# A change to a kernel

A Trainium2 kernel in raw Bass. Each change is traced through the code before it is run; then its result is given, and at the end why.

## The kernel

This version passes the check below. Parts that the changes do not touch are left out, as marked.

~~~python
import concourse.bass as bass
from concourse import mybir
from contextlib import ExitStack
def gnn_two_layer_kernel(nc: bass.Bass, A: dict, out: bass.AP, debug=False):
    F32 = mybir.dt.float32
    I32 = mybir.dt.int32
    BF16 = mybir.dt.bfloat16
    ALU = mybir.AluOpType
    ACT = mybir.ActivationFunctionType
    X_AXIS = mybir.AxisListType.X
    ds = bass.ds
    P = 128
    N, D = A["x"].shape
    E = A["src"].shape[0]
    H = A["edge_attr_8"].shape[1]
    DH = D // H
    NRBF = A["edge_attr_20"].shape[1]
    C = A["L1_gnn_W_in2f_s"].shape[0]
    FD = A["L0_gnn_W1"].shape[1]
    KT = D // P
    FT = FD // P
    NT = -(-N // P)
    NP = NT * P
    NH = NP // 2
    ROWS = [min(P, N - P * t) for t in range(NT)]
    TILE_PIECES = sum(1 + (r % 16 > 0) for r in ROWS)
# ... lines 27 to 46 stand in the diff
    LOG2 = 0.6931471805599453
    Y0 = (4.0 * 3.141592653589793) ** -0.5
    Y1 = (3.0 / (4.0 * 3.141592653589793)) ** 0.5
    RC = C ** -0.5
    R2F = (2 * C) ** -0.5
    NCOMP = 8
# ... lines 53 to 59 stand in the diff
            return ctx.enter_context(nc.sbuf_tensor(name, shape, dt))
        def dram(name, shape, dt=F32):
# ... lines 62 to 68 stand in the diff
            def carve(width, dt=F32, parts=P):
                words = width if dt != BF16 else width // 2
                a = tensor[0:parts, at[0]:at[0] + words]
                at[0] += words
                assert at[0] <= tensor.shape[1], (at[0], tensor.shape)
                return a if dt == F32 else a.bitcast(dt)
# ... lines 75 to 78 left out
        BIG = sb("BIG", [P, KT * NP + 2 * FT * D])
        HT, PART1, PART2 = BIG[:, 0:KT * NP], BIG[:, KT * NP:KT * NP + FT * D], BIG[:, KT * NP + FT * D:]
        ARENA = sb("ARENA", [P, FT * NP])
# ... lines 82 to 91 left out
        W1_PIECES, W2_PIECES = FD // D, 6
        carve = region(PART2[:, 0:PACK1_AT])
        raw0 = carve(2 * EC * H, parts=EP).rearrange("p (a c h) -> p a c h", a=2, h=H)
        raw_r = carve(EC * 3, parts=EP).rearrange("p (c i) -> p c i", i=3)
        rsq = carve(EC * 3, parts=EP).rearrange("p (c i) -> p c i", i=3)
        rnorm = carve(EC * 2, parts=EP).rearrange("p (a c) -> p a c", a=2)
# ... lines 98 to 124 stand in the diff
        xin, xin_t, xst = gelu_t[:, 0:4, :], gelu_t[:, 4:8, :], gelu_t[:, 8:12, :]
        assert C == P
        carve = region(HN)
        M = carve(2 * 2 * 9 * HF).rearrange("p (w u m f) -> p w u m f", w=2, u=2, m=9)
        carve = region(H0)
        xg = carve(4 * 2 * 4 * HF).rearrange("p (w u j f) -> p w u j f", w=4, u=2, j=4)
        hs = carve(2 * 2 * P).rearrange("p (w n) -> p w n", w=2)
        carve = region(PART2)
# ... lines 133 to 136 left out
        carve = region(ARENA)
        agg1 = carve(NT * NCOMP * C).rearrange("p (t m f) -> p t m f", t=NT, m=NCOMP)
        s_z = carve(NP)
        s_e = carve(NP)
# ... lines 141 to 169 stand in the diff
        ones = sb("ones", [P, P])
        tri = sb("tri", [P, P])
# ... lines 172 to 176 left out
        minus_pen = sb("minus_pen", [P, 1])
# ... lines 178 to 181 left out
        wf1 = sb("wf1", [NRBF, C])
        bf1 = sb("bf1", [C, 1])
        wf2 = sb("wf2", [P, 2, 4 * HF])
# ... lines 185 to 197 stand in the diff
            return PS[:, b:b + 2, :].rearrange("p b n -> p (b n)")
# ... lines 199 to 201 left out
        def pieces(rows):
            whole = rows - rows % 16
            return [(a, b) for a, b in ((0, whole), (whole, rows)) if a < b]
        sems = {}
        def S(name):
            if name not in sems:
                sems[name] = ctx.enter_context(nc.semaphore(name))
            return sems[name]
# ... lines 210 to 216 left out
        class LoopChain:
# ... lines 218 to 221 left out
            def __call__(self, ins):
                self.n += 1
                ins.then_inc(self.sem, 1)
                self.eng.wait_ge(self.sem, self.base + self.i * self.per + self.n)
            def mark(self, ins):
                self.n += 1
                ins.then_inc(self.sem, 1)
                return self.base + self.i * self.per + self.n
        def turns(eng, body, ring, n):
            def step(first, k, i):
# ... lines 232 to 244 stand in the diff
            return PS[:, 2 * j:2 * j + 2, 0:NH]
        def s_pair(u, j):
# ... lines 247 to 252 stand in the diff
        block = ctx.enter_context(nc.Block())
        @block.sync
        def _(sp):
            for j, name in enumerate(("dst", "src")):
                for a, b in pieces(EP):
                    sp.dma_start(keyi[a:b, j, :], A[name].rearrange("(p c) -> p c", p=EP)[a:b, :]).then_inc(S("ld_keys"), 16)
            for j, name in enumerate(("edge_attr_8", "edge_attr_8_n2")):
                for a, b in pieces(EP):
                    sp.dma_start(raw0[a:b, j, :, :],
                                 A[name].rearrange("(p c) h -> p c h", p=EP)[a:b, :, :]).then_inc(S("ld_bias"), 16)
            def fill(k):
# ... lines 264 to 299 left out
            sp.dma_start(WO[:, :, :], A["L0_gnn_Wo"].rearrange("(k p) n -> p k n", p=P)).then_inc(S("ld_wo"), 16)
            def reload(k):
                sp.wait_ge(S(f"scattered{k}"), 16 * EC)
                sp.dma_start(slots[k][:, :, :],
                             slots_dram[k][:, :].rearrange("(p c) w -> p c w", p=P)).then_inc(S(f"ld_slots{k}"), 16)
            reload(0)
            sp.wait_ge(S("st_v"), 16 * TILE_PIECES)
            for j, name in enumerate(("L0_gnn_bo", "L0_gnn_b2")):
                sp.dma_start(brow[:, j * D:(j + 1) * D], A[name].rearrange("(a n) -> a n", a=1).to_broadcast([P, D])
# ... lines 309 to 320 stand in the diff
                at = slice(f * W2_EARLY // W2_PIECES, (f + 1) * W2_EARLY // W2_PIECES)
                sp.dma_start(w2[:, at, :], w2_dram[:, at, :]).then_inc(S("ld_w2a"), 16)
            reload(1)
            sp.dma_start(w2[:, W2_EARLY:, :], w2_dram[:, W2_EARLY:, :]).then_inc(S("ld_w2b"), 16)
            for t in range(NT):
                sp.wait_ge(S("x_rows"), t + 1)
# ... lines 327 to 337 left out
        def _(pool):
# ... lines 339 to 341 left out
            pool.memset(slots0[:, :, 0:1], -1.0).then_inc(S("dummy"), 1)
            pool.memset(zer[:, :], 0.0).then_inc(S("consts"), 1)
            pool.memset(eps[:, :], EPS).then_inc(S("consts"), 1)
            pool.memset(ones[:, :], 1.0).then_inc(S("consts"), 1)
            link(pool.memset(ident[:, :], 0.0))
            pool.affine_select(out=ident[:, :], in_=ident[:, :], compare_op=ALU.not_equal, fill=1.0, base=0,
                               pattern=[[-1, P]], channel_multiplier=1).then_inc(S("consts"), 1)
            link(pool.memset(tri[:, :], 1.0))
            pool.affine_select(out=tri[:, :], in_=tri[:, :], compare_op=ALU.is_gt, fill=0.0, base=0,
# ... lines 351 to 358 stand in the diff
                for c in range(EC):
# ... lines 360 to 371 left out
            pool.affine_select(out=ident_b[:, :], in_=ident_b[:, :], compare_op=ALU.not_equal, fill=1.0, base=0,
                               pattern=[[-1, P]], channel_multiplier=1)
            for u in range(4):
# ... lines 375 to 386 stand in the diff
                pool.indirect_dma_start(out=logit[:, c, :], out_offset=None, in_=s_table[:, :],
                                        in_offset=bass.IndirectOffsetOnAxis(ap=gidx[:, 2, c:c + 1], axis=0)
                                        ).then_inc(S(f"s_in{k % 4}"), 16)
            pool.wait_ge(S("ld_b2rows"), 32)
# ... lines 391 to 397 stand in the diff
                                        in_offset=bass.IndirectOffsetOnAxis(ap=gidx[:, 0, c:c + 1], axis=0)
                                        ).then_inc(S(f"v_in{c % VR}"), 16)
            scatter_edges(1, W1)
            pool.wait_ge(S("slots_ready"), 2)
# ... lines 402 to 416 left out
        def _(act):
# ... lines 418 to 447 left out
            for n, b in enumerate(QK_ORDER):
                act.wait_ge(S("qk_mm"), n + 1)
                act.activation(qk_t[:, b, :].rearrange("p (a n) -> p a n", a=2),
# ... lines 451 to 479 stand in the diff
            for n, (what, t) in enumerate(WO_STEPS):
# ... lines 481 to 487 left out
                else:
                    for k in range(KT):
                        ins = act.activation(dst[:, k, :], block_t[:, k, :], ACT.Identity,
                                             scale=lnp[:, 2, k:k + 1], bias=lnp[:, 3, k:k + 1])
                ins.then_inc(S("tr_sb"), 1)
            for f in range(FT):
                act.wait_ge(S("w1_mm"), f + 1)
                act.activation(gelu_t[:, f, :].rearrange("p (a n) -> p a n", a=2),
                               PS[:, 4 + 2 * (f % 2):6 + 2 * (f % 2), 0:NH], ACT.Gelu,
                               bias=b1col[:, f:f + 1]).then_inc(S("gelu"), 1)
# ... lines 498 to 521 left out
            for half in range(2):
# ... lines 523 to 525 left out
                def filters_out(n, w):
                    act.wait_ge(S("w_mm"), n + base + 1)
                    act.wait_ge(S("m_done"), n + base + 1)
                    for u in range(2):
                        ins = act.activation(wcut[:, w, u, :, :].rearrange("p b f -> p (b f)"),
                                             PS[:, 5 + w, u * 4 * HF:(u + 1) * 4 * HF], ACT.Identity,
                                             scale=slots1[:, ds(n * 2 + u, 1), 2])
# ... lines 533 to 556 left out
            act.activation(s_e[:, :], s_t[:, :], ACT.Ln, bias=1.0).then_inc(S("s_ln"), 1)
        @block.vector
        def _(dve):
            link = Chain(dve, "dve_chain")
            for name in ("msg_done", "agg_mm", "m_done", "w_sb", "agg1_mm"):
                dve.sem_inc(S(name), 2)
            dve.wait_ge(S("consts"), 1)
            dve.wait_ge(S("ld_keys"), 32 * EDGE_PIECES)
# ... lines 565 to 576 stand in the diff
                dve.sem_inc(S("counts"), 1)
                if k == 0:
                    link(dve.tensor_copy(out=keyf[:, 1, :], in_=keyi[:, 1, :]))
# ... lines 580 to 617 stand in the diff
            dve.sem_inc(S("packed"), 1)
            dve.wait_ge(S("consts"), 7)
# ... lines 620 to 643 left out
            dve.wait_ge(S("ld_r"), 32 * EDGE_PIECES)
# ... lines 645 to 650 stand in the diff
            dve.wait_ge(S("rnorm_done"), 1)
# ... lines 652 to 655 left out
            dve.sem_inc(S("packed"), 1)
# ... lines 657 to 663 left out
            for t in range(NT):
                dve.wait_ge(S("v0_mm"), t + 1)
                if t >= 4:
                    dve.wait_ge(S("st_v"), 16 * 4)
# ... lines 668 to 679 stand in the diff
                dve.wait_ge(S(f"st_s{b}"), stored_s(max(range(b, SU, 3))))
# ... lines 681 to 699 stand in the diff
                lg = logit[:, 4 * k:4 * k + 4, :]
# ... lines 701 to 704 left out
                parts = [lg3[:, w, :, part * H:(part + 1) * H] for part in range(3)]
# ... lines 706 to 709 left out
                dve.tensor_copy(out=parts[2], in_=lg_rest).then_inc(S("split"), 1)
            def chunk_max(c):
                dve.wait_ge(S("mask_t"), c + 1)
# ... lines 713 to 746 stand in the diff
                    dve.wait_ge(S("agg_mm"), c + 3 - MR)
                dve.tensor_scalar(O[:, m, :], iota_n[:, :], local[:, 0, ds(c, 1)], None, ALU.is_equal
                                  ).then_inc(S("oh2_done"), 1)
                dve.wait_ge(S(f"v_in{v}"), i * 16 + 16)
                dve.tensor_tensor(out=msgs[:, m, :].rearrange("p (h d) -> p h d", h=H),
# ... lines 752 to 758 stand in the diff
                                          op0=ALU.is_equal, op1=ALU.add))
            link(dve.reciprocal(den[:, 0, :], den[:, 1, :]))
            for t in range(NT):
                dve.tensor_tensor(out=hn[:, t, :].rearrange("p (h d) -> p h d", h=H),
                                  in0=PS[:, t, :].rearrange("p (h d) -> p h d", h=H),
                                  in1=den[:, 0, t * H:(t + 1) * H].unsqueeze(2).to_broadcast([P, H, DH]),
                                  op=ALU.mult).then_inc(S("att_sb"), 1)
# ... lines 766 to 921 left out
            for t in range(NT):
# ... lines 923 to 928 left out
                dve.sem_inc(S("out_rows"), 1)
        @block.tensor
        def _(pe):
# ... lines 932 to 939 stand in the diff
                pe.wait_ge(S(ready), NT)
# ... lines 941 to 961 left out
            for u in range(SU):
                t, a = u // 2, u % 2
                for j in range(KT):
                    if u:
                        pe.wait_ge(S("s_sb") if j % 2 else S("s_sb_a"), 2 * (u - 1) + j // 2 + 1)
                    for z in range(2):
                        rows = slice(z * DH, (z + 1) * DH)
# ... lines 969 to 981 left out
            def transpose_quad(k):
                w = k % 2
# ... lines 984 to 1006 stand in the diff
            def load_tiles(c, n, key):
                _, tiles = nc.values_load_multi_w_load_instructions(
# ... lines 1009 to 1013 left out
            pe.wait_ge(S("edge_consts"), 1)
# ... lines 1015 to 1047 stand in the diff
                    load_tiles(c, VR, 0)
                tile = turn_tiles[v]
                pe.wait_ge(S("msg_done"), c + 3)
                pe.matmul(PS[:, ds(tile, 1), :].rearrange("p a n -> p (a n)"), O[:, m, :], msgs[:, m, :],
                          start=False, stop=False)
# ... lines 1053 to 1059 stand in the diff
                for k in range(KT):
# ... lines 1061 to 1141 left out
            pe.wait_ge(S("tiles"), 2)
# ... lines 1143 to 1219 left out
~~~

## The check

Each version is built for the chip and then run in the instruction-level simulator with its race detector on. The run must end, and the outputs must be finite and agree with the reference within bounds. A version can fail by a data race, a semaphore race, a deadlock, NaN or inf, wrong values, a read of memory that it has not written, or a refusal by the build. The simulator fills memory that was never written with NaN and refuses most reads of bytes that still belong to an earlier tile.

## Change 1, to the kernel above

~~~diff
--- before.py
+++ after.py
@@ -27,20 +27,25 @@
     EP = next(p for p in range(P, 0, -1) if E % p == 0)
     EC = E // EP
     EDGE_PIECES = 1 + (EP % 16 > 0)
-    CH = (E + NT * (P - 1)) // P
-    CH += -CH % 4
-    SLOTS = CH * P
+    TW = (P // 2, P)
+    NB = tuple(-(-N // w) for w in TW)
+    CHS = tuple((lambda n: n + -n % 4)((E + b * (P - 1)) // P) for b in NB)
+    CH0, CH = CHS
+    PAIRS = CH0 // 2
+    NBM = max(NB)
     W0 = 3 + H
     W1 = 6 + NRBF
     HF = C // 2
     G4 = 4
     GB = 3
-    QB = 21
+    QB = 15
+    MXB = -(-PAIRS // QB)
     QUADS = CH // 4
+    QUADS0 = CH0 // 4
     WARM = 20
     SU = 2 * NT
-    MR = 3
-    VR = 6
+    MR = 4
+    VR = 8
     ZB = CH // (G4 * GB)
     PENALTY = 1e30
     EPS = 1e-5
@@ -53,7 +58,7 @@
     COMP_SCALE = [Y0 * RC * R2F, Y1 * RC * R2F * 3 ** -0.5] + [Y0 * RC * R2F] * 3 + [Y1 * RC * R2F] * 3
     SL = 8
     SG = EC // SL
-    assert CH % VR == 0 and VR % MR == 0 and MR <= 4 and EC % (2 * SL) == 0 and CH % (G4 * GB) == 0 and CH % QB == 0 and CH % G4 == 0 and QB * 3 * H <= 512 and D == 4 * C
+    assert CH0 % VR == 0 and VR % MR == 0 and MR <= 4 and CH0 % 4 == 0 and CH % (G4 * GB) == 0 and CH % G4 == 0 and QB * 3 * H <= 512 and MXB <= 3 and D == 4 * C
     ctx = ExitStack()
     with ctx:
         def sb(name, shape, dt=F32):
@@ -62,7 +67,7 @@
             return nc.dram_tensor(name, shape, dt, kind="ExternalOutput" if debug else "Internal")
         s_table = dram("s_table", [N * N, H])
         v_table = dram("v_table", [N, D])
-        slots_dram = [dram("slots0_dram", [SLOTS, W0]), dram("slots1_dram", [SLOTS, W1])]
+        slots_dram = [dram("slots0_dram", [CH0 * P, W0]), dram("slots1_dram", [CH * P, W1])]
         x_table = [dram(f"x_table{h}", [N, 4 * HF]) for h in range(2)]
         def region(tensor):
             at = [0]
@@ -98,27 +103,27 @@
         pack = [carve(EC * W0, parts=EP).rearrange("p (c w) -> p c w", w=W0),
                 PART2[0:EP, PACK1_AT:].rearrange("p (c w) -> p c w", w=W1)]
         keyf = carve(2 * EC, parts=EP).rearrange("p (k c) -> p k c", k=2)
-        ge = carve((NT + 1) * EC, parts=EP).rearrange("p (t c) -> p t c", c=EC)
-        in_b = carve(NT * EC, parts=EP).rearrange("p (t c) -> p t c", c=EC)
-        cum = carve(NT * EC, parts=EP).rearrange("p (t c) -> p t c", c=EC)
+        ge = carve((NBM + 1) * EC, parts=EP).rearrange("p (t c) -> p t c", c=EC)
+        in_b = carve(NBM * EC, parts=EP).rearrange("p (t c) -> p t c", c=EC)
+        cum = carve(NBM * EC, parts=EP).rearrange("p (t c) -> p t c", c=EC)
         carve = region(PART2[:, 0:PACK1_AT])
-        OTb = carve(SLOTS, BF16)
+        OTb = carve(PAIRS * P, BF16)
         carve = region(ARENA)
         qk_t = carve(2 * KT * NP).rearrange("p (b n) -> p b n", b=2 * KT)
         s_buf = [carve(NH * H), carve(NH * H), HN[:, :]]
         vg = ARENA[:, 0:VR * D].rearrange("p (v n) -> p v n", v=VR)
         assert VR * D <= NT * D + 4 * D and NH * H == NT * D
         carve = region(ARENA[:, NT * D + 7 * D:NT * D + 10 * D])
-        one_hots = carve(2 * 4 * P, BF16).rearrange("p (w u n) -> p w u n", w=2, u=4)
-        pen = carve(2 * 4 * P, BF16).rearrange("p (w n) -> p w n", w=2)
+        one_hots = carve(2 * 2 * P, BF16).rearrange("p (w i n) -> p w i n", w=2, i=2)
+        pen = carve(2 * 2 * P, BF16).rearrange("p (w n) -> p w n", w=2)
         lg3 = carve(2 * 4 * 32, BF16).rearrange("p (w u k) -> p w u k", w=2, u=4)
         lg_t = carve(2 * P, BF16).rearrange("p (w n) -> p w n", w=2)
         lg_rest = carve(4 * H).rearrange("p (u h) -> p u h", u=4)
         msgs = ARENA[:, NT * D + 4 * D:NT * D + (4 + MR) * D].rearrange("p (m n) -> p m n", m=MR)
         v_st = PART1[:, KT * 3 * D:].rearrange("p (u n) -> p u n", u=4)
-        new_tile = ARENA[:, NT * D + 6 * D + 2 * H * P:][:, 0:2 * H * CH].rearrange("p (w n) -> p w n", w=2)
-        assert 2 * H * CH <= 4 * D
-        h_t = BIG[:, 0:SLOTS]
+        new_tile = ARENA[:, NT * D + 6 * D + 2 * H * P:][:, 0:2 * H * PAIRS].rearrange("p (w n) -> p w n", w=2)
+        assert 2 * H * PAIRS <= 4 * D
+        h_t = BIG[:, 0:CH * P]
         carve = region(HN)
         ft = carve(2 * G4 * P).rearrange("p (r n) -> p r n", r=2)
         zln = [carve(GB * G4 * P), H0[:, 0:GB * G4 * P]]
@@ -141,29 +146,39 @@
         s_t = carve(NP)
         v_t = carve(3 * NP).rearrange("p (i n) -> p i n", i=3)
         keyi = sb("keyi", [EP, 2, EC], I32)
-        zer = sb("zer", [P, CH])
-        small = sb("small", [P, 2, 4, NT])
-        small_i = sb("small_i", [P, 2, NT], I32)
-        start = sb("start", [P, 2, NT])
-        offs = sb("offs", [P, 2, NT])
+        zer = sb("zer", [P, CH0])
+        small = sb("small", [P, 2, 4, NBM])
+        small_i = sb("small_i", [P, 2, NBM], I32)
+        start = sb("start", [P, 2, NBM])
+        offs = sb("offs", [P, 2, NBM])
         pos = sb("pos", [EP, 2, EC], I32)
-        iota_c = sb("iota_c", [P, CH])
+        iota_c = sb("iota_c", [P, CH0])
+        iota_m = sb("iota_m", [P, CH0])
         iota_n = sb("iota_n", [P, P])
-        tilef = sb("tilef", [P, 2, CH])
-        tilei = sb("tilei", [P, 2, CH], I32)
-        slots0 = sb("slots0", [P, CH, W0])
+        tilef = sb("tilef", [P, 2, CH0])
+        tile_p = sb("tile_p", [P, CH0])
+        tilei = sb("tilei", [P, 2, CH0], I32)
+        slots0 = sb("slots0", [P, CH0, W0])
         slots1 = sb("slots1", [P, CH, W1])
         slots = [slots0, slots1]
-        local = sb("local", [P, 2, CH])
-        gidx = sb("gidx", [P, 3, CH], I32)
-        logit = sb("logit", [P, CH, H])
+        local = sb("local", [P, 2, CH0])
+        local_w = sb("local_w", [P, CH0])
+        gidx = sb("gidx", [P, 3, CH0], I32)
+        logit = sb("logit", [P, CH0, H])
         head_of = sb("head_of", [P, H], BF16)
-        pick = sb("pick", [P, H, P], BF16)
+        pick = sb("pick", [P, 2, H, P], BF16)
+        half_of = sb("half_of", [P, 2, 2], BF16)
+        head_half = sb("head_half", [P, 2, 2, H], BF16)
+        swap = sb("swap", [P, P])
+        apart = sb("apart", [P, 1])
         iota_b = sb("iota_b", [P, P], BF16)
         qk_bias = sb("qk_bias", [P, 2 * KT])
-        cmax = sb("cmax", [P, H, CH])
-        mc = sb("mc", [P, H, CH])
-        mc3 = sb("mc3", [P, CH, 3, H], BF16)
+        cmax_all = sb("cmax_all", [P, 4 * C])
+        cmax = cmax_all[:, 0:H * PAIRS].rearrange("p (h c) -> p h c", h=H)
+        mc_all = sb("mc_all", [P, 4 * C])
+        mc = mc_all[:, 0:H * PAIRS].rearrange("p (h c) -> p h c", h=H)
+        assert H * PAIRS <= 4 * C
+        mc3 = sb("mc3", [P, PAIRS, 3, H], BF16)
         O = sb("O", [P, 4, P])
         ident_b = sb("ident_b", [P, P], BF16)
         ident = sb("ident", [P, P])
@@ -185,13 +200,13 @@
         BROWS = 65
         bf2 = sb("bf2", [BROWS, 2, 4 * HF], BF16)
         ones_b = sb("ones_b", [BROWS, P], BF16)
-        wfr = mc[:, :, :].rearrange("p h c -> p (h c)")[:, 0:4 * C]
+        wfr = mc_all[:, :]
         zero_w = sb("zero_w", [P, 512], BF16)
         win = sb("win", [P, 2, C])
         w1sv = sb("w1sv", [P, 2, 2, C])
         w2sv = sb("w2sv", [P, 2, C])
-        bfraw = cmax[0:1, :, :].rearrange("p h c -> p (h c)")[:, 0:4 * C]
-        bf2_part = cmax[0:1, :, :].rearrange("p h c -> p (h c)").bitcast(BF16)[:, 0:4 * C]
+        bfraw = cmax_all[0:1, :]
+        bf2_part = cmax_all[0:1, :].bitcast(BF16)[:, 0:4 * C]
         bf2_rest = brow[0:1, 2 * D:2 * D + 4 * C]
         PS = ctx.enter_context(nc.psum_tensor("PS", [P, 8, 512], F32))
         def pair(b):
@@ -232,13 +247,13 @@
                 body(first + k, k % ring, i + k // ring)
             for k in range(n):
                 step(0, k, 0)
-            with eng.Fori(1, CH // n - 1) as j:
+            with eng.Fori(1, CH0 // n - 1) as j:
                 for k in range(n):
                     step(j * n, k, j * (n // ring))
             for k in range(n):
-                step(CH - n, k, (CH - n) // ring)
+                step(CH0 - n, k, (CH0 - n) // ring)
         def within(c, back=0, ahead=0):
-            return not isinstance(c, int) or (c - back >= 0 and c + ahead < CH)
+            return not isinstance(c, int) or (c - back >= 0 and c + ahead < CH0)
         QK_ORDER = [b for j in range(KT) for b in (j, KT + j)]
         QK_BANKS = (4, 6, 2)
         def s_psum(u, j):
@@ -247,6 +262,14 @@
             return s_buf[u % 3].rearrange("p (n h) -> p h n", h=H)[:, 2 * j:2 * j + 2, :]
         def stored_s(u):
             return 16 * sum(1 + (ROWS[w // 2] % 16 > 0) for w in range(u % 3, u + 1, 3))
+        def half_col(i, z):
+            return half_of[:, i, z:z + 1]
+        def mx_rows(n):
+            b, z = n // 2, n % 2
+            p0, p1 = QB * b, min(QB * (b + 1), PAIRS)
+            return logit[:, 2 * p0 + z:2 * p1:2, :]
+        def mx_banks(n):
+            return (6, 7, 4, 5, 2, 3)[n]
         WO_STEPS = [("att", 0), ("att", 1), ("att", 2), ("norm", 0), ("att", 3), ("norm", 1), ("att", 4),
                     ("norm", 2), ("norm", 3), ("norm", 4)]
         assert NT == 5
@@ -309,12 +332,12 @@
                              ).then_inc(S("ld_b2rows"), 16)
             for n in range(KT * W1_PIECES):
                 k, at = n // W1_PIECES, slice(n % W1_PIECES * D, (n % W1_PIECES + 1) * D)
-                sp.wait_ge(S("max_done"), (n + 1) * CH // (KT * W1_PIECES + 1))
+                sp.wait_ge(S("max_done"), (n + 1) * PAIRS // (KT * W1_PIECES + 1))
                 sp.dma_start(w1[:, k, at], A["L0_gnn_W1"][k * P:(k + 1) * P, at]).then_inc(S("ld_w1"), 16)
-            sp.wait_ge(S("exp_done"), CH // QB)
+            sp.wait_ge(S("exp_done"), 2 * MXB)
             sp.dma_start(wfr, A["L1_gnn_Wf2"][:, 0:4 * C]).then_inc(S("ld_wf2"), 16)
             sp.dma_start(bfraw, A["L1_gnn_bf2"][0:4 * C].rearrange("(a n) -> a n", a=1)).then_inc(S("ld_wf2"), 16)
-            sp.wait_ge(S("mx_mm"), CH)
+            sp.wait_ge(S("mx_mm"), PAIRS)
             w2_dram = A["L0_gnn_W2"].rearrange("(f p) n -> p f n", p=P)
             for f in range(W2_PIECES):
                 sp.wait_ge(S("w1_mm"), f + 1)
@@ -351,8 +374,12 @@
                                pattern=[[1, P]], channel_multiplier=-1).then_inc(S("consts"), 1)
             pool.iota(iota_n[:, :], pattern=[[1, P]], base=0, channel_multiplier=0,
                       allow_small_or_imprecise_dtypes=True).then_inc(S("consts"), 1)
-            pool.iota(iota_c[:, :], pattern=[[1, CH]], base=0, channel_multiplier=0,
-                      allow_small_or_imprecise_dtypes=True).then_inc(S("consts"), 1)
+            pool.iota(iota_c[:, :], pattern=[[1, CH0]], base=0, channel_multiplier=0,
+                      allow_small_or_imprecise_dtypes=True)
+            for z in range(2):
+                ins = pool.iota(iota_m[:, z:CH0:2], pattern=[[1 - 2 * z, PAIRS]], base=z * (CH0 - 1), channel_multiplier=0,
+                                allow_small_or_imprecise_dtypes=True)
+            ins.then_inc(S("consts"), 1)
             def scatter_edges(k, w):
                 pool.wait_ge(S("packed"), k + 1)
                 pool.wait_ge(S(f"filled{k}"), 16)
@@ -375,12 +402,21 @@
                 for part in range(3):
                     link(pool.affine_select(out=head_of[:, :], in_=head_of[:, :], compare_op=ALU.not_equal, fill=1.0,
                                             base=-32 * u - H * part, pattern=[[-1, H]], channel_multiplier=1))
+            link(pool.memset(half_of[:, :, :], 0.0))
+            for i in range(2):
+                for z in range(2):
+                    a = 64 * i + 32 * z
+                    link(pool.memset(half_of[a:a + 32, i, z:z + 1], 1.0))
+            link(pool.memset(swap[:, :], 0.0))
+            for d in (P // 2, -P // 2):
+                link(pool.affine_select(out=swap[:, :], in_=swap[:, :], compare_op=ALU.not_equal, fill=1.0, base=d,
+                                        pattern=[[-1, P]], channel_multiplier=1))
             pool.sem_inc(S("edge_consts"), 1)
             scatter_edges(0, W0)
-            pool.wait_ge(S("slots_ready"), 1)
+            pool.wait_ge(S("pairs_ready"), 1)
             for b in range(3):
                 pool.wait_ge(S(f"st_s{b}"), stored_s(max(range(b, SU, 3))))
-            for c in range(CH):
+            for c in range(CH0):
                 k = c // 4
                 if c % 4 == 0 and k >= 4:
                     pool.wait_ge(S(f"s_in{k % 4}"), 64 * (k // 4))
@@ -391,7 +427,7 @@
             pool.tensor_tensor(out=h0, in0=h0, in1=brow[:, 0:D].unsqueeze(1).to_broadcast([P, NT, D]), op=ALU.add
                                ).then_inc(S("res_bo"), 1)
             pool.wait_ge(S("st_v"), 16 * TILE_PIECES)
-            for c in range(CH):
+            for c in range(CH0):
                 if c >= VR:
                     pool.wait_ge(S("msg_done"), c - VR + 3)
                 pool.indirect_dma_start(out=vg[:, c % VR, :], out_offset=None, in_=v_table[:, :],
@@ -451,29 +487,32 @@
                                PS[:, QK_BANKS[n % 3]:QK_BANKS[n % 3] + 2, 0:NH], ACT.Identity, bias=qk_bias[:, b:b + 1],
                                scale=float(D) ** -0.5 if b < KT else 1.0).then_inc(S("qk_sb"), 1)
             act.wait_ge(S("edge_consts"), 1)
-            act.activation(pick[:, :, :], head_of[:, :].unsqueeze(2).to_broadcast([P, H, P]), ACT.Copy
-                           ).then_inc(S("pick_done"), 1)
+            act.wait_ge(S("head_half"), 1)
+            for i in range(2):
+                for z in range(2):
+                    ins = act.activation(pick[:, i, :, z * P // 2:(z + 1) * P // 2],
+                                         head_half[:, i, z, :].unsqueeze(2).to_broadcast([P, H, P // 2]), ACT.Copy)
+            ins.then_inc(S("pick_done"), 1)
             for u in range(SU):
                 if u >= 3:
                     act.wait_ge(S(f"st_s{u % 3}"), stored_s(u - 3))
                 for j in range(0, KT, 2):
                     act.wait_ge(S("s_mm"), KT * u + j + 1)
                     act.activation(s_pair(u, j), s_psum(u, j), ACT.Copy).then_inc(S("s_sb_a"), 1)
-            for k in range(QUADS):
+            for k in range(QUADS0):
                 w = k % 2
                 act.wait_ge(S("ot_ps"), k + 1)
-                act.activation(OTb[:, 4 * k * P:4 * (k + 1) * P], PS[:, 4 + w, :], ACT.Copy).then_inc(S("ot_b"), 1)
+                act.activation(OTb[:, 2 * k * P:2 * (k + 1) * P], PS[:, 4 + w, 0:2 * P], ACT.Copy).then_inc(S("ot_b"), 1)
                 if k >= 2:
-                    act.wait_ge(S("mask_t"), 4 * (k - 1))
-                act.activation(pen[:, w, :], PS[:, 4 + w, :], ACT.Identity, bias=minus_pen[:, :], scale=PENALTY
+                    act.wait_ge(S("mask_t"), 2 * (k - 1))
+                act.activation(pen[:, w, :], PS[:, 4 + w, 0:2 * P], ACT.Identity, bias=minus_pen[:, :], scale=PENALTY
                                ).then_inc(S("pen_done"), 1)
                 act.wait_ge(S("lgt_ps"), k + 1)
                 act.activation(lg_t[:, w, :], PS[:, 6 + w, 0:P], ACT.Copy).then_inc(S("lgt_sb"), 1)
             link(act.activation(std[:, 0:1], eps[:, :], ACT.Exp))
-            for b in range(CH // QB):
-                act.wait_ge(S("shifted"), b + 1)
-                act.activation(logit[:, QB * b:QB * (b + 1), :], logit[:, QB * b:QB * (b + 1), :], ACT.Exp
-                               ).then_inc(S("exp_done"), 1)
+            for n in range(2 * MXB):
+                act.wait_ge(S("shifted"), n + 1)
+                act.activation(mx_rows(n), mx_rows(n), ACT.Exp).then_inc(S("exp_done"), 1)
             def sqrt_tile(k, t):
                 act.wait_ge(S(f"ln{k}_stats"), t + 1)
                 act.activation(std[:, t:t + 1], mv[:, t, 1:2], ACT.Sqrt, bias=eps[:, :]).then_inc(S(f"ln{k}_std"), 1)
@@ -565,12 +604,13 @@
             def bucket(k):
                 link(dve.tensor_copy(out=keyf[:, k, :], in_=keyi[:, k, :]))
                 dve.memset(ge[:, 0, :], 1.0)
-                link(dve.memset(ge[:, NT, :], 0.0))
-                for t in range(1, NT):
-                    ins = dve.tensor_scalar(ge[:, t, :], keyf[:, k, :], float(P * t), None, ALU.is_ge)
+                nb = NB[k]
+                link(dve.memset(ge[:, nb, :], 0.0))
+                for t in range(1, nb):
+                    ins = dve.tensor_scalar(ge[:, t, :], keyf[:, k, :], float(TW[k] * t), None, ALU.is_ge)
                 link(ins)
-                link(dve.tensor_tensor(out=in_b, in0=ge[:, 0:NT, :], in1=ge[:, 1:NT + 1, :], op=ALU.subtract))
-                for t in range(NT):
+                link(dve.tensor_tensor(out=in_b[:, 0:nb, :], in0=ge[:, 0:nb, :], in1=ge[:, 1:nb + 1, :], op=ALU.subtract))
+                for t in range(nb):
                     ins = dve.tensor_tensor_scan(out=cum[:, t, :], data0=in_b[:, t, :], data1=zer[0:EP, 0:EC],
                                                  initial=0.0, op0=ALU.add, op1=ALU.add)
                 link(ins)
@@ -580,38 +620,50 @@
                     link(dve.scalar_tensor_tensor(out=pack[0].bitcast(I32)[:, :, 2], in0=keyf[:, 0, :], scalar=float(N),
                                                   in1=keyf[:, 1, :], op0=ALU.mult, op1=ALU.add))
                 dve.wait_ge(S("prefix"), k + 1)
-                link(dve.tensor_copy(out=small[:, k, 0:2, :], in_=PS[:, 0, 0:2 * NT].rearrange("p (a t) -> p a t", a=2)))
+                link(dve.tensor_copy(out=small[:, k, 0:2, 0:nb], in_=PS[:, 0, 0:2 * nb].rearrange("p (a t) -> p a t", a=2)))
                 dve.sem_inc(S("prefix_sb"), 1)
-                link(dve.tensor_scalar(small[:, k, 2, :], small[:, k, 1, :], float(P - 1), None, ALU.add))
-                link(dve.tensor_copy(out=small_i[:, k, :], in_=small[:, k, 2, :]))
-                link(dve.tensor_scalar(small_i[:, k, :], small_i[:, k, :], 7, None, ALU.arith_shift_right))
-                link(dve.tensor_copy(out=small[:, k, 3, :], in_=small_i[:, k, :]))
+                link(dve.tensor_scalar(small[:, k, 2, 0:nb], small[:, k, 1, 0:nb], float(P - 1), None, ALU.add))
+                link(dve.tensor_copy(out=small_i[:, k, 0:nb], in_=small[:, k, 2, 0:nb]))
+                link(dve.tensor_scalar(small_i[:, k, 0:nb], small_i[:, k, 0:nb], 7, None, ALU.arith_shift_right))
+                link(dve.tensor_copy(out=small[:, k, 3, 0:nb], in_=small_i[:, k, 0:nb]))
                 link(dve.memset(start[:, k, 0:1], 0.0))
-                link(dve.tensor_tensor_scan(out=start[:, k, 1:NT], data0=small[:, k, 3, 0:NT - 1],
-                                            data1=zer[:, 0:NT - 1], initial=0.0, op0=ALU.add, op1=ALU.add))
-                link(dve.scalar_tensor_tensor(out=offs[:, k, :], in0=start[:, k, :], scalar=float(P),
-                                              in1=small[:, k, 0, :], op0=ALU.mult, op1=ALU.add))
-                link(dve.tensor_scalar(offs[:, k, :], offs[:, k, :], -1.0, None, ALU.add))
-                for t in range(NT):
+                link(dve.tensor_tensor_scan(out=start[:, k, 1:nb], data0=small[:, k, 3, 0:nb - 1],
+                                            data1=zer[:, 0:nb - 1], initial=0.0, op0=ALU.add, op1=ALU.add))
+                link(dve.scalar_tensor_tensor(out=offs[:, k, 0:nb], in0=start[:, k, 0:nb], scalar=float(P),
+                                              in1=small[:, k, 0, 0:nb], op0=ALU.mult, op1=ALU.add))
+                link(dve.tensor_scalar(offs[:, k, 0:nb], offs[:, k, 0:nb], -1.0, None, ALU.add))
+                for t in range(nb):
                     ins = dve.scalar_tensor_tensor(out=ge[:, t, :], in0=cum[:, t, :], scalar=offs[0:EP, k, t:t + 1],
                                                    in1=in_b[:, t, :], op0=ALU.add, op1=ALU.mult)
                 link(ins)
-                link(dve.tensor_reduce(out=cum[:, 0, :], in_=ge[:, 0:NT, :].rearrange("p t c -> p c t"),
+                link(dve.tensor_reduce(out=cum[:, 0, :], in_=ge[:, 0:nb, :].rearrange("p t c -> p c t"),
                                        axis=X_AXIS, op=ALU.add))
                 link(dve.tensor_copy(out=pos[:, k, :], in_=cum[:, 0, :]))
                 link(dve.tensor_scalar(pos[:, k, :], pos[:, k, :], 7, None, ALU.arith_shift_right))
                 link(dve.tensor_copy(out=cum[:, 1, :], in_=pos[:, k, :]))
-                link(dve.tensor_scalar(cum[:, 1, :], cum[:, 1, :], float(1 - P * CH), None, ALU.mult))
-                link(dve.scalar_tensor_tensor(out=pos[:, k, :], in0=cum[:, 0, :], scalar=float(CH), in1=cum[:, 1, :],
+                at, col = cum[:, 1, :], cum[:, 1, :]
+                link(dve.scalar_tensor_tensor(out=cum[:, 0, :], in0=at, scalar=float(-P), in1=cum[:, 0, :],
+                                              op0=ALU.mult, op1=ALU.add))
+                if k == 0:
+                    col = cum[:, 2, :]
+                    link(dve.tensor_scalar(col, at, -2.0, float(2 * CH0 - 1), ALU.mult, ALU.add))
+                    link(dve.scalar_tensor_tensor(out=col, in0=at, scalar=2.0, in1=col, op0=ALU.mult, op1=ALU.min))
+                link(dve.scalar_tensor_tensor(out=pos[:, k, :], in0=cum[:, 0, :], scalar=float(CHS[k]), in1=col,
                                               op0=ALU.mult, op1=ALU.add))
                 dve.tensor_copy(out=pack[k][:, :, 0], in_=keyf[:, k, :])
                 link(dve.tensor_copy(out=pack[k].bitcast(I32)[:, :, 1], in_=keyi[:, 1 - k, :]))
             def chunk_tiles(k):
-                link(dve.tensor_scalar(tilef[:, k, :], iota_c[:, :], start[:, k, 1:2], None, ALU.is_ge))
-                for t in range(2, NT):
-                    link(dve.scalar_tensor_tensor(out=tilef[:, k, :], in0=iota_c[:, :], scalar=start[:, k, t:t + 1],
+                chunk = iota_c if k else iota_m
+                link(dve.tensor_scalar(tilef[:, k, :], chunk[:, :], start[:, k, 1:2], None, ALU.is_ge))
+                for t in range(2, NB[k]):
+                    link(dve.scalar_tensor_tensor(out=tilef[:, k, :], in0=chunk[:, :], scalar=start[:, k, t:t + 1],
                                                   in1=tilef[:, k, :], op0=ALU.is_ge, op1=ALU.add))
-                dve.tensor_copy(out=tilei[:, k, :], in_=tilef[:, k, :]).then_inc(S("tiles"), 1)
+                if k == 0:
+                    link(dve.tensor_copy(out=tilei[:, 0, :], in_=tilef[:, 0, :]))
+                    link(dve.tensor_scalar(tilei[:, 0, :], tilei[:, 0, :], 1, None, ALU.arith_shift_right))
+                    dve.tensor_copy(out=tile_p[:, :], in_=tilei[:, 0, :]).then_inc(S("tiles"), 1)
+                else:
+                    dve.tensor_copy(out=tilei[:, k, :], in_=tilef[:, k, :]).then_inc(S("tiles"), 1)
             bucket(0)
             dve.wait_ge(S("ld_bias"), 32 * EDGE_PIECES)
             link(dve.tensor_tensor(out=pack[0][:, :, 3:W0], in0=raw0[:, 0, :, :], in1=raw0[:, 1, :, :], op=ALU.add))
@@ -645,6 +697,11 @@
             link(dve.tensor_tensor(out=rsq, in0=raw_r, in1=raw_r, op=ALU.mult))
             link(dve.tensor_reduce(out=rnorm[:, 0, :], in_=rsq, axis=X_AXIS, op=ALU.add))
             dve.sem_inc(S("rsq_done"), 1)
+            dve.wait_ge(S("edge_consts"), 1)
+            for i in range(2):
+                for z in range(2):
+                    ins = dve.tensor_scalar(head_half[:, i, z, :], head_of[:, :], half_col(i, z), None, ALU.mult)
+            ins.then_inc(S("head_half"), 1)
             bucket(1)
             chunk_tiles(1)
             dve.wait_ge(S("ld_f"), 16 * EDGE_PIECES)
@@ -668,12 +725,16 @@
                 dve.tensor_tensor(out=v_st[:, t % 4, :], in0=PS[:, 2 * (t % 4), :], in1=brow[:, 2 * D:], op=ALU.add
                                   ).then_inc(S("v_rows"), 1)
             def slot_data(k):
+                n = CHS[k]
                 dve.wait_ge(S(f"ld_slots{k}"), 16)
-                link(dve.scalar_tensor_tensor(out=local[:, k, :], in0=tilef[:, k, :], scalar=float(-P),
-                                              in1=slots[k][:, :, 0], op0=ALU.mult, op1=ALU.add))
-                link(dve.tensor_copy(out=gidx[:, k, :], in_=slots[k][:, :, :].bitcast(I32)[:, :, 1]))
                 if k == 0:
                     link(dve.tensor_copy(out=gidx[:, 2, :], in_=slots[0][:, :, :].bitcast(I32)[:, :, 2]))
+                    dve.sem_inc(S("pairs_ready"), 1)
+                    link(dve.scalar_tensor_tensor(out=local_w[:, :], in0=tilef[:, 0, :], scalar=float(-TW[0]),
+                                                  in1=slots[0][:, :, 0], op0=ALU.mult, op1=ALU.add))
+                link(dve.scalar_tensor_tensor(out=local[:, k, 0:n], in0=tilef[:, k, 0:n] if k else tile_p[:, :],
+                                              scalar=float(-P), in1=slots[k][:, :, 0], op0=ALU.mult, op1=ALU.add))
+                link(dve.tensor_copy(out=gidx[:, k, 0:n], in_=slots[k][:, :, :].bitcast(I32)[:, :, 1]))
                 dve.sem_inc(S("slots_ready"), 1)
             slot_data(0)
             for b in range(3):
@@ -681,19 +742,26 @@
             link(dve.memset(lg3, 0.0))
             edge = new_tile.rearrange("p w (h c) -> p w h c", h=H)
             link(dve.memset(new_tile, 1.0))
-            for w in range(2):
-                link(dve.tensor_tensor(out=edge[:, w, :, 1 - w:CH - w],
-                                       in0=tilef[:, 0, 1:CH].unsqueeze(1).to_broadcast([P, H, CH - 1]),
-                                       in1=tilef[:, 0, 0:CH - 1].unsqueeze(1).to_broadcast([P, H, CH - 1]),
-                                       op=ALU.not_equal))
+            for z in range(2):
+                rows = slice(z * P // 2, (z + 1) * P // 2)
+                first = tilef[rows, 0, z:CH0:2]
+                for w in range(2):
+                    link(dve.tensor_tensor(out=edge[rows, w, :, 1 - w:PAIRS - w],
+                                           in0=first[:, 1:PAIRS].unsqueeze(1).to_broadcast([P // 2, H, PAIRS - 1]),
+                                           in1=first[:, 0:PAIRS - 1].unsqueeze(1).to_broadcast([P // 2, H, PAIRS - 1]),
+                                           op=ALU.not_equal))
             dve.tensor_scalar(new_tile, new_tile, -PENALTY, None, ALU.mult)
+            link(dve.tensor_tensor(out=apart[:, :], in0=tilef[:, 0, CH0 - 2:CH0 - 1], in1=tilef[:, 0, CH0 - 1:CH0],
+                                   op=ALU.not_equal))
+            link(dve.tensor_scalar(apart[:, :], apart[:, :], -PENALTY, None, ALU.mult))
             def onehots(k):
                 w = k % 2
                 if k >= 2:
                     dve.wait_ge(S("ot_ps"), k - 1)
                 for u in range(4):
-                    ins = dve.tensor_scalar(one_hots[:, w, u, :], iota_b[:, :], local[:, 0, 4 * k + u:4 * k + u + 1], None,
-                                            ALU.is_equal)
+                    c = 4 * k + u
+                    ins = dve.tensor_scalar(one_hots[:, w, u // 2, u % 2 * P // 2:(u % 2 + 1) * P // 2], iota_b[:, 0:P // 2],
+                                            local_w[:, c:c + 1], None, ALU.is_equal)
                 ins.then_inc(S("oh_done"), 1)
             def logits(k):
                 w = k % 2
@@ -713,34 +781,40 @@
                 dve.tensor_reduce(out=cmax[:, :, c], in_=pair(2 * (c % 2)).rearrange("p (h n) -> p h n", h=H),
                                   axis=X_AXIS, op=ALU.max).then_inc(S("max_done"), 1)
             onehots(0)
-            for k in range(QUADS + 1):
-                if k < QUADS:
-                    if k + 1 < QUADS:
+            for k in range(QUADS0 + 1):
+                if k < QUADS0:
+                    if k + 1 < QUADS0:
                         onehots(k + 1)
                     logits(k)
                 if k:
-                    for u in range(4):
-                        chunk_max(4 * k - 4 + u)
-            dve.wait_ge(S("max_done"), CH)
-            running, whole = mc[:, :, :].rearrange("p h c -> p (h c)"), cmax[:, :, :].rearrange("p h c -> p (h c)")
+                    for i in range(2):
+                        chunk_max(2 * k - 2 + i)
+            dve.wait_ge(S("max_done"), PAIRS)
+            running, whole = mc_all[:, 0:H * PAIRS], cmax_all[:, 0:H * PAIRS]
             link(dve.tensor_tensor_scan(out=running, data0=new_tile[:, 0, :], data1=whole,
                                         initial=0.0, op0=ALU.add, op1=ALU.max))
+            dve.sem_inc(S("half_max"), 1)
+            dve.wait_ge(S("swapped"), 1)
+            link(dve.scalar_tensor_tensor(out=mc[:, :, PAIRS - 1], in0=PS[:, 4, 0:H], scalar=apart[:, :],
+                                          in1=mc[:, :, PAIRS - 1], op0=ALU.add, op1=ALU.max))
             link(dve.tensor_tensor_scan(out=whole[:, ::-1], data0=new_tile[:, 1, ::-1], data1=running[:, ::-1],
                                         initial=0.0, op0=ALU.add, op1=ALU.max))
-            whole = cmax[:, :, :].rearrange("p h c -> p c h")
+            whole = cmax.rearrange("p h c -> p c h")
             for part in range(3):
                 link(dve.tensor_copy(out=mc3[:, :, part, :], in_=whole))
                 if part < 2:
                     link(dve.tensor_tensor(out=whole, in0=whole, in1=mc3[:, :, part, :], op=ALU.subtract))
             dve.sem_inc(S("mc_done"), 1)
-            for b in range(CH // QB):
-                dve.wait_ge(S("mx_mm"), QB * (b + 1))
+            for n in range(2 * MXB):
+                b, z = n // 2, n % 2
+                width = min(QB, PAIRS - QB * b)
+                dve.wait_ge(S("mx_mm"), QB * b + width)
+                mx = PS[:, mx_banks(n), 0:width * 3 * H].rearrange("p (c a h) -> p c a h", a=3, h=H)
+                lg = mx_rows(n)
                 for part in range(3):
-                    lg = logit[:, QB * b:QB * (b + 1), :]
-                    mx = PS[:, 6 + b % 2, 0:QB * 3 * H].rearrange("p (c a h) -> p c a h", a=3, h=H)[:, :, part, :]
-                    link(dve.tensor_tensor(out=lg, in0=lg, in1=mx, op=ALU.subtract))
+                    link(dve.tensor_tensor(out=lg, in0=lg, in1=mx[:, :, part, :], op=ALU.subtract))
                 dve.sem_inc(S("shifted"), 1)
-            dve.wait_ge(S("exp_done"), CH // QB)
+            dve.wait_ge(S("exp_done"), 2 * MXB)
             def second_pass(c, v, i):
                 m = v % MR
                 if within(c, back=MR):
@@ -752,7 +826,7 @@
                                   in0=vg[:, v, :].rearrange("p (h d) -> p h d", h=H),
                                   in1=logit[:, ds(c, 1), :].rearrange("p a h -> p (a h)").unsqueeze(2).to_broadcast([P, H, DH]),
                                   op=ALU.mult).then_inc(S("msg_done"), 1)
-            turns(dve, second_pass, VR, 12)
+            turns(dve, second_pass, VR, VR)
             dve.wait_ge(S("agg_closed"), 1)
             link(dve.tensor_copy(out=den[:, 0, :], in_=PS[:, 5, 0:NT * H]))
             link(dve.scalar_tensor_tensor(out=den[:, 1, :], in0=den[:, 0, :], scalar=0.0, in1=den[:, 0, :],
@@ -932,8 +1006,9 @@
             pe.wait_ge(S("consts"), 7)
             def bucket_sums(k):
                 pe.wait_ge(S("counts"), k + 1)
-                pe.matmul(PS[:, 0, 0:NT], tri[0:EP, :], cum[:, :, EC - 1], start=True, stop=True)
-                pe.matmul(PS[:, 0, NT:2 * NT], ones[0:EP, :], cum[:, :, EC - 1], start=True, stop=True
+                nb = NB[k]
+                pe.matmul(PS[:, 0, 0:nb], tri[0:EP, :], cum[:, 0:nb, EC - 1], start=True, stop=True)
+                pe.matmul(PS[:, 0, nb:2 * nb], ones[0:EP, :], cum[:, 0:nb, EC - 1], start=True, stop=True
                           ).then_inc(S("prefix"), 1)
             bucket_sums(0)
             def transposes(groups, ready, done, freed, src, banks):
@@ -984,23 +1059,23 @@
                 pe.wait_ge(S("oh_done"), k + 1)
                 if k >= 2:
                     pe.wait_ge(S("pen_done"), k - 1)
-                for u in range(4):
-                    ins = pe.matmul(PS[:, 4 + w, u * P:(u + 1) * P], one_hots[:, w, u, :], ident_b[:, :], start=True, stop=True)
+                for i in range(2):
+                    ins = pe.matmul(PS[:, 4 + w, i * P:(i + 1) * P], one_hots[:, w, i, :], ident_b[:, :], start=True, stop=True)
                 ins.then_inc(S("ot_ps"), 1)
                 pe.wait_ge(S("split"), k + 1)
                 if k >= 2:
                     pe.wait_ge(S("lgt_sb"), k - 1)
                 pe.matmul(PS[:, 6 + w, 0:P], lg3[:, w, :, :].rearrange("p u k -> p (u k)"), ident_b[:, :], start=True, stop=True
                           ).then_inc(S("lgt_ps"), 1)
-            def spread(c, u, w):
-                rows = slice(32 * u, 32 * u + 3 * H)
-                if c >= 2:
-                    pe.wait_ge(S("max_done"), c - 1)
+            def spread(p, i, w):
+                rows = slice(64 * i, 64 * i + 64)
+                if p >= 2:
+                    pe.wait_ge(S("max_done"), p - 1)
                 for b in range(2):
-                    pe.matmul(PS[:, 2 * (c % 2) + b, :], ident_b[:, :],
-                              pen[:, w, u * P:(u + 1) * P].unsqueeze(1).to_broadcast([P, H // 2, P]), start=True, stop=False)
+                    pe.matmul(PS[:, 2 * (p % 2) + b, :], ident_b[:, :],
+                              pen[:, w, i * P:(i + 1) * P].unsqueeze(1).to_broadcast([P, H // 2, P]), start=True, stop=False)
                     for h in range(H // 2):
-                        ins = pe.matmul(PS[:, 2 * (c % 2) + b, h * P:(h + 1) * P], pick[rows, b * H // 2 + h, :],
+                        ins = pe.matmul(PS[:, 2 * (p % 2) + b, h * P:(h + 1) * P], pick[rows, i, b * H // 2 + h, :],
                                         lg_t[rows, w, :], start=False, stop=(h == H // 2 - 1))
                 ins.then_inc(S("mask_t"), 1)
             turn_tiles = []
@@ -1015,33 +1090,38 @@
             pe.wait_ge(S("pick_done"), 1)
             pe.wait_ge(S("slots_ready"), 1)
             for n in range(WARM):
-                pe.matmul(PS[:, n % 2, :], ident_b[:, :], pick[:, 0:4, :].rearrange("p h n -> p (h n)"), start=True, stop=True)
+                pe.matmul(PS[:, n % 2, :], ident_b[:, :], pick[:, 0, 0:4, :].rearrange("p h n -> p (h n)"), start=True, stop=True)
             transpose_quad(0)
-            for k in range(QUADS):
-                if k + 1 < QUADS:
+            for k in range(QUADS0):
+                if k + 1 < QUADS0:
                     transpose_quad(k + 1)
                 pe.wait_ge(S("pen_done"), k + 1)
                 pe.wait_ge(S("lgt_sb"), k + 1)
-                for u in range(4):
-                    spread(4 * k + u, u, k % 2)
+                for i in range(2):
+                    spread(2 * k + i, i, k % 2)
             zeros_l, zeros_r = zero_w[:, 0:P], zero_w[:, :]
             def open_close(banks, start):
                 for b in banks:
                     ins = pe.matmul(PS[:, b, :], zeros_l, zeros_r, start=start, stop=not start)
                 return ins
-            pe.wait_ge(S("max_done"), CH)
-            pe.wait_ge(S("pen_done"), QUADS)
+            pe.wait_ge(S("max_done"), PAIRS)
+            pe.wait_ge(S("pen_done"), QUADS0)
             pe.wait_ge(S("tiles"), 1)
-            open_close(range(6), True)
-            pe.wait_ge(S("ot_b"), QUADS)
+            open_close((0, 1), True)
+            pe.wait_ge(S("half_max"), 1)
+            pe.matmul(PS[:, 4, 0:H], swap[:, :], mc[:, :, PAIRS - 1], start=True, stop=True).then_inc(S("swapped"), 1)
+            pe.wait_ge(S("ot_b"), QUADS0)
             pe.wait_ge(S("mc_done"), 1)
-            for c in range(CH):
-                b = c // QB
-                if b >= 2:
-                    pe.wait_ge(S("shifted"), b - 1)
-                pe.matmul(PS[:, 6 + b % 2, c % QB * 3 * H:(c % QB + 1) * 3 * H], OTb[:, c * P:(c + 1) * P],
-                          mc3[:, c, :, :].rearrange("p a h -> p (a h)"),
-                          start=True, stop=True).then_inc(S("mx_mm"), 1)
+            for p in range(PAIRS):
+                n = p // QB * 2
+                at = slice(p % QB * 3 * H, (p % QB + 1) * 3 * H)
+                for z in range(2):
+                    rows = slice(z * P // 2, (z + 1) * P // 2)
+                    ins = pe.matmul(PS[:, mx_banks(n + z), at], OTb[rows, p * P:(p + 1) * P],
+                                    mc3[rows, p, :, :].rearrange("p a h -> p (a h)"), start=True, stop=True)
+                ins.then_inc(S("mx_mm"), 1)
+            pe.wait_ge(S("shifted"), 2 * MXB)
+            open_close(range(2, 6), True)
             def second_pass(c, v, i):
                 m = v % MR
                 if v == 0:
@@ -1053,7 +1133,7 @@
                 pe.matmul(PS[:, 5, ds(tile * H, H)], O[:, m, :],
                           logit[:, ds(c, 1), :].rearrange("p a h -> p (a h)"),
                           start=False, stop=False).then_inc(S("agg_mm"), 1)
-            turns(pe, second_pass, VR, 12)
+            turns(pe, second_pass, VR, VR)
             open_close(range(6), False).then_inc(S("agg_closed"), 1)
             def output_projection(t):
                 pe.wait_ge(S("tr_sb"), WO_STEPS.index(("att", t)) + 1)
~~~

### Trace

1. The hunks, in diff order.
- Constants: `TW`, `NB`, `CHS`, `CH0`, `PAIRS`, `NBM`; `QB` 21→15; `MR` 3→4; `VR` 6→8; new assert.
- `slots0_dram` takes CH0*P rows.
- Carves: `ge`, `in_b`, `cum` grow to `NBM`; `OTb`, `one_hots`, `pen`, `new_tile` become pair-shaped.
- SBUF tensors: `iota_m`, `tile_p`, `local_w`, `half_of`, `head_half`, `swap`, `apart` are new; `pick` doubles; `cmax_all`, `mc_all` are fixed at 4*C.
- `turns` runs over CH0; helpers `mx_rows`, `mx_banks` (6,7,4,5,2,3).
- SP waits count PAIRS and 2*MXB.
- Pool: `iota_m`, `half_of`, `swap`; the first wait becomes `pairs_ready`; loops over CH0.
- ACT: `pick` from `head_half`; QUADS0; exp in 2*MXB pieces.
- DVE: bucket, chunk_tiles, `head_half`, slot_data, edges, `apart`, one-hots, swap step, shift loop, ring of 8.
- PE: prefix widths, pair transposes, spread, swap matmul, mx matmuls, banks 2 to 5 opened late.

2. Shapes. `NH * H == NT * D` with NT=5, NP=640 and H=8 gives D=512. The old divisibility asserts make CH a multiple of 84. With CH=84, E lies in 9733..10244. For E=10000 and N above 576, CH0=(10000+1270)//128=88; 88%8=0, PAIRS=44 and MXB=3, so the assert holds. E and N are not printed; the values are consistent, not proved. For those values EC=80, and if FT=16 and `PACK1_AT` leaves 8192−2080=6112 words, the carve is 1920+880+160+880+800+800=5440 and fits.

3. Is the slot permutation right? `iota_m` puts p in column 2p and 87−p in column 2p+1. The bucket writes `min(2a, 175-2a)`: a=0→0, a=43→86, a=44→87, a=87→1. Both agree. The row is partition*88+col, matching `(p c) w`. `tile_p` is `tilef`>>1, the 128-wide tile. `local_w` is −1 minus a nonnegative multiple for a pad if its key is −1, so no one-hot matches.

4. Does each half see its own logits? Chunk 4k+2i+z has logits in `lg_t` rows 64i+32z. `half_of[a:a+32, i, z]` uses a=64i+32z, so `pick` gives node half z exactly that chunk. Rows 24..31 of each group are zero through `lg3`. Pair p uses banks 2*(p%2) and the next, and p%2=i, so the two row tiles go to different banks.

5. Does the maximum join across halves? Both halves scan p upward; they meet at p=43, chunks 43 and 44. `swap` has ones at j=p±64; PE waits `half_max`, writes bank 4, and DVE waits `swapped` before reading. `apart` adds −1e30 when the tiles differ. The backward scan then carries the joined value back. It holds.

6. Banks. The swap into bank 4 follows `pen_done` ≥ 22, and the `ot_b` copy precedes each pen on ACT, which the Trainium skill calls strict FIFO. Banks 2 and 3 follow `max_done`; 6 and 7 follow `lgt_sb` 22. Each mx bank is filled once; DVE waits 15, 30, 44. `open_close(range(2,6), True)` follows `shifted` ≥ 6. Banks 0 and 1, opened earlier, take no other write before the second pass. Nothing collides.

7. Ring growth. `vg` is 0..8D and `msgs` 9D..13D. Its slot m=3 (12D..13D) lies over `one_hots` and `pen`, 256+256 words. Their last PE reads precede `max_done` 44, which DVE waited for. The `msg_done` value c−8+3 and `agg_mm` value c+3−4 match the preset of 2. Fori runs 1..10, and the last trip starts at 80. It closes on printed lines; buffers in omitted lines remain unchecked.

8. New operands. `head_half` uses a bf16 pointer scalar, which the Trainium skill's VectorE page allows. `edge_consts` follows linked Pool writes. `iota_m` covers both parities before `consts`; the last iota carries the increment, and each Pool core works in order. DVE issues `head_half` before bucket(1), and Pool posts `edge_consts` before waiting on `packed`, so no cycle appears.

9. The moved wait. Pool used to wait `slots_ready` ≥ 1; now it waits `pairs_ready` ≥ 1. In slot_data(0) DVE runs `gidx[:, 2, :]`, then `dve.sem_inc(S("pairs_ready"), 1)`, then `local_w`, `local`, and only then `gidx[:, k, 0:n]`, followed by `slots_ready`. The logit gathers read `gidx[:, 2, c:c+1]`, so they are covered. Does anything cover the V gathers?

10. The V gather reads `gidx[:, 0, c:c + 1]`. Pool's waits between are: `st_s0..2`, `s_in`, `ld_b2rows` ≥ 32, `st_v`, and `msg_done` only `if c >= VR`. For c=0..7 no `msg_done` wait exists. `st_v` rests on `v_rows`, which DVE issues before slot_data(0). `ld_b2rows` is an SP load behind `st_v` and reload(0), itself behind `scattered0`. The `st_s` stores need DVE copies, but DVE after slot_data(0) only waits for those same stores, so these copies precede it. `s_in` counts Pool's own gathers.

11. Could the next `slots_ready` wait help? `pool.wait_ge(S("slots_ready"), 2)` stands after the V loop and scatter_edges(1), too late. For c=8 onward `msg_done` supplies an order, since second_pass follows slot_data on DVE. For c=0..7 the DVE write of `gidx[:, 0, :]` and Pool's indirect read have no semaphore path. In time, 88 logit gathers probably outlast three small DVE operations, so values would likely be right; the order is still absent.

12. Weighing. The algebra, banks and rings hold on the printed lines. The one fault is the unordered first V gathers on `gidx[:, 0, :]`; it exists on every schedule for a detector that follows semaphores, though stale indices would be rare. A build refusal over space or an unseen name is the lesser risk. The forecast is a data race on `gidx` between the vector write and Pool's gather.

Verdict before the run: it fails with a data race (chance of passing: 14 in 100).

### Result

The version failed with a data race.

~~~text
RaceCondition: Single-core race (core 0)
READ(gidx) without proper synchronization with prior op WRITE(gidx) which is DVE instruction #178, but this READ is only synchronized with DVE instructions through #175.
Prior Instruction I-2988 : DVE TensorCopy wait:S[dve_chain]>=98 out=[dt.int32@gidx_set:[[264, 128], [1, 88]]] in=[dt.int32@slots0_set+1:[[968, 128], [11, 88]]]  update:S[dve_chain]++1
Current Instruction I-853 :  PL DMACopy out=[dt.float32@ARENA_set:[[10240, 128], [1, 512]]] in=[dt.float32@v_table_set:[[512, 625], [1, 512]], dt.int32@gidx_set:[[264, 128], [1, 1]], R[Pool_last_index_851]] queue=qPoolDynamic mode=Copy oob_is_err=True cce_op=AluOpType.bypass single_packet=False ant_dge_precooked=False  update:S[v_in0]+=16
~~~

## Trying a fix

Steps 9 to 11 found this fault: I-2988, DVE #178, writes `gidx[:, 0, :]`; Pool's I-853, updating `v_in0`, is ordered only through #175. The V loop needs `slots_ready` 1 first. Waiting there keeps the early `pairs_ready` start of the logit gathers.

~~~diff
--- before.py
+++ after.py
@@ -428,4 +428,5 @@
                                ).then_inc(S("res_bo"), 1)
             pool.wait_ge(S("st_v"), 16 * TILE_PIECES)
+            pool.wait_ge(S("slots_ready"), 1)
             for c in range(CH0):
                 if c >= VR:
~~~

The increment of `slots_ready` follows the linked copy into `gidx`, so the new wait orders every V gather after it. DVE reaches that increment without needing a V gather, so no cycle arises, and the second increment follows the first on DVE. The remaining risk is a fault hidden behind this one, in the wider rings, the late opening of banks 2 to 5 or left-out layer code; a pass is the likelier outcome. Chance of passing: 73 in 100.

The patched version passed the check.

The pass confirms that the added `slots_ready` wait ends the reported race and that the check shows no further fault; the patched version was not run on a chip. The patch cures the fault: the needed copy now precedes all V gathers. The early `pairs_ready` start of the logit gathers stays. Raising `pairs_ready` only after that copy would also mend it, but would give up that head start.

## Why change 1 failed

Before the change, `pool.wait_ge(S("slots_ready"), 1)` ahead of the logit loop protected both the logit gathers and the V gathers.

The rule is the Trainium skill's: engines run in parallel and synchronize only through semaphores. So a chip could gather with stale indices; no chip was run.

The trace in hindsight. The forecast before the run was right. Steps 9 to 11 decided it, and the message confirms the missing order. Step 7 is false in "Fori runs 1..10": `eng.Fori(1, CH0 // n - 1)` has bounds 1 and 10, and since the unrolled tail starts at `CH0 - n` = 80, the loop must cover 1..9, its last trip starting at 72. Step 10 rested partly on left-out lines for the `st_s` stores, and steps 11 and 12 guessed at timing, which the run does not settle. The result settles step 2's CH0 and N: `gidx` rows hold 264 = 3*88 words and `v_table` has 625 rows.

To carry over. When a wait is replaced by one on an earlier semaphore, list every later read or write, on that engine or ordered through it, that leaned on the old wait, and check what orders it now. Include the first trips of a ring that skip its back-pressure wait.
